# Post-norm transformer layer: causal attention, then a butterfly-weight GELU feed-forward

A Trainium2 kernel in raw Bass, and a series of changes to it. Each change is traced through the code, then its result is given.

The kernel runs 32 units, one per batch and head pair, each a window of 12 steps over query chunks and key tiles. Queries and keys are split into high and low float32r parts: `scores` multiplies `KHL` by `QH` and then `KH1` by `QL`, where `KH1` holds high keys beside ones and `QL` holds low queries beside a row with the negated maximum. The PE makes projections, scores, value products and transposes; ScalarE writes high parts and exponentials; VectorE writes low parts, maxima, residuals and normalisations; GpSimd masks, sets constants and composes the butterfly weights. The sync engine's DMAs duplicate halves (`copies`), place the maxima (`rows`) and spread the softmax inverses (`inverses`). Counting semaphores order the engines and DMAs, and a feed-forward pass over eight token groups follows the last window.

## The inputs

The reference program's inputs, by name, type and shape:

~~~text
L0_attn_x_BSE: float32 [4, 1024, 128]
L0_attn_w_q: float32 [128, 16, 64]
L0_attn_w_k: float32 [128, 16, 64]
L0_attn_w_v: float32 [128, 16, 64]
L0_attn_w_o: float32 [128, 16, 64]
L0_ffn_W_exp: float32 [128, 512]
L0_ffn_b_exp: float32 [512]
L0_ffn_up_weights: float32 [9, 256, 2, 2]
L0_ffn_up_bias: float32 [512]
L0_ffn_down_weights: float32 [9, 256, 2, 2]
L0_ffn_W_con: float32 [512, 128]
L0_ffn_b_con: float32 [128]
L0_ffn_down_bias: float32 [128]
~~~

## The kernel

This version passes the check below. Parts that the changes do not touch are left out, as marked.

~~~python
from contextlib import ExitStack
import concourse.bass as bass
from concourse import mybir
from concourse.alu_op_type import AluOpType as ALU
ACT = mybir.ActivationFunctionType
F32 = mybir.dt.float32
F32R = mybir.dt.float32r
AX_X = mybir.AxisListType.X
P = 128
B, S, D = 4, 1024, 128
H, K = 16, 64
PAIRS = H // 2
UNITS = B * PAIRS
TILES = S // P
CH = 512
CHUNKS = S // CH
TPC = CH // P
HID = 512
HT = HID // P
STAGES = 9
BLOCK_STAGES = 7
DOWN_LAG = 3
EPS = 1e-5
LOWEST = -3.0e38
STEPS = [(qc, kt) for qc in range(CHUNKS) for kt in range(TPC * (qc + 1))]
NS = len(STEPS)
START = [max(0, kt * P - qc * CH) for qc, kt in STEPS]
DIAG = [kt >= TPC * qc for qc, kt in STEPS]
ND = sum(DIAG)
SUMS = [(2 if START[s] else 1) if STEPS[s][1] == 1 else int(STEPS[s][1] > 1) for s in range(NS)]
NA = sum(SUMS)
PRING = 9
LAST_OF = [max(s for s in range(NS) if STEPS[s][0] == qc) for qc in range(CHUNKS)]
FIRST_OF = [min(s for s in range(NS) if STEPS[s][0] == qc) for qc in range(CHUNKS)]
def diags_until(s):
    return sum(DIAG[:s])
def adds_until(s):
    return sum(SUMS[:s]) if s >= 0 else -sum(SUMS[s:])
def adds_reading(s):
    return adds_until(s + 2 if STEPS[s][1] == 0 else s + 1)
PV_AFTER = {1: [-5, -4, -3, -2, -1], 8: [0, 1, 2, 3], 9: [4, 5, 6]}
PV_LEFT = [s + NS for ss in PV_AFTER.values() for s in ss if s < 0]
assert sorted(s % NS for ss in PV_AFTER.values() for s in ss) == list(range(NS))
MAXES = [("max", ((h, 0, 0), (h, 1, 0))) for h in range(2)]
# ... lines 45 to 49 left out
BETWEEN, BEHIND, LATE = range(3)
FILL = [[[], [], []] for _ in range(NS)]
# ... lines 52 to 62 left out
COMPOSE_AFTER = [4, 5, 9]
RECIP_AFTER = 2
SCALE_AFTER = 6
OUT_AT = ((11, 1), (11, 2))
FILLERS = [(s, place, f) for s in range(NS) for place in range(3) for f in FILL[s][place]]
EARLY = ("proj", 0, 0)
LAST_PROJ = ("proj", 1, 1)
assert sum(f[0] == "max" for _, _, f in FILLERS) == len(MAXES)
STAGE_UNIT = [1 + 5 * n // 3 for n in range(2 * STAGES + 1)]
COMPOSE = {}
# ... lines 73 to 77 left out
NWORK = 4
LAY_UNITS = TILES // 2
LAY_AT = (8, 2)
EARLY_GROUPS = 2 * (B - 1)
LAST_NORM_AT = (1, 1)
LAST_SCALE = 4
X1_AT = {("x1", g): (UNITS - 1, g + 2 + 4 * (g > 2), 2) for g in range(EARLY_GROUPS)} | {("w2", 0): (UNITS - 1, 11, 2)}
NORMALISE_AT = {t: ((t // TILES + 1) * PAIRS + 3 + t % TILES, 10) for t in range((B - 2) * TILES)}
NORMALISE_AT |= {t: ((B - 1) * PAIRS + 3 + t % TILES // 2, 9 + t % 2) for t in range((B - 2) * TILES, (B - 1) * TILES)}
DEVIATION_AT = {(b + 1) * PAIRS + 2: b for b in range(B - 1)}
OUT_BACK = {0: 1, 1: 2}
def unit_fillers(u):
    b, n = u // PAIRS, u % PAIRS
    rows = []
    for s, place, f in FILLERS:
        if f[0] == "norm":
            missing = u < 1
        elif f == EARLY:
            missing = u + 2 >= UNITS
        elif f[0] == "v":
            missing = u + 1 >= UNITS
        else:
            missing = u + 1 >= UNITS
        if not missing:
            rows.append(LAST_NORM_AT + (f,) if f[0] == "norm" and u == UNITS - 1 else (s, place, f))
    if u >= 2:
        rows.append(OUT_AT[u % 2] + (("out", u % 2, u - OUT_BACK[u % 2]),))
    rows += [(s, place, f) for f, (unit, s, place) in X1_AT.items() if unit == u]
    if 0 < b < B - 1 and n < LAY_UNITS:
        rows.append(LAY_AT + (("lay", b + 1, n),))
    return sorted(rows, key=lambda row: row[:2])
PREFETCH = [("proj", 0, 0), ("v", 0), ("proj", 1, 0), ("proj", 0, 1), ("v", 1), ("proj", 1, 1)] + MAXES + [("mt",), ("proj", 0, 0)]
# ... lines 110 to 118 left out
LAST_NORM, LAST_OUT = n, n + 1
def fillers_at(u, s, place):
    return [(f, n) for at, p, f, n in SCHEDULE[u] if (at, p) == (s, place)]
NSC = 2
# ... lines 123 to 136 left out
def post_norm_layer(nc, x, w_q, w_k, w_v, w_o, W_exp, b_exp, up_w, up_b, down_w, W_con, b_con, down_b, out):
    ctx = ExitStack()
    with ctx:
        def sb(name, shape, dt=F32):
            return ctx.enter_context(nc.sbuf_tensor(name, shape, dt))
        def sem(name):
            return ctx.enter_context(nc.semaphore(name))
        X = sb("X", [P, B * TILES, D])
        XTH = sb("XTH", [P, 2 * S], F32R)
        XTL = sb("XTL", [P, 2 * S], F32R)
        WQKV = sb("WQKV", [P, 3, H * K])
        WOT = sb("WOT", [P, PAIRS, D])
        OT = sb("OT", [P, 3, CHUNKS, CH])
        QH = sb("QH", [P, 2, 2, S], F32R)
        QL = sb("QL", [P, 2, 2, S], F32R)
        KHL = sb("KHL", [P, 2, 2, S], F32R)
        KH1 = sb("KH1", [P, 2, 2, S], F32R)
        PR = sb("PR", [P, PRING, 2, CH])
        SUM = sb("SUM", [P, 3, 2, CH])
        VLO = sb("VLO", [P, 4, TPC, 2 * K])
        VHI = sb("VHI", [P, 2, TPC, 2 * K])
        WST = sb("WST", [P, 2, 2, P], F32R)
        WSV = sb("WSV", [P, 2, 2 * P], F32R)
        CMASK = sb("CMASK", [P, CH])
        IDN = sb("IDN", [P, P])
        ONES = sb("ONES", [P, K])
        R0 = sb("R0", [P, CH])
        R = sb("R", [P, CHUNKS, CH])
        RCOL = sb("RCOL", [P, 2, 4 * CH // P])
        RROW = nc.dram_tensor("RROW", [2, CHUNKS * CH], F32, kind="Internal").ap()
        MP = sb("MP", [P, 2 * TILES, 2])
        NEGM = sb("NEGM", [P, P])
        NROW = sb("NROW", [2 * TILES, P], F32R)
        MV = sb("MV", [P, B * TILES, 2])
        BS = sb("BS", [P, TPC, 6])
        RSTD = sb("RSTD", [P, B * TILES])
        HALF = sb("HALF", [P, B * TILES])
        W1 = sb("W1", [P, HID])
        SW = sb("SW", [P, 2 * HID])
        W2 = sb("W2", [P, HT, D])
        BC = sb("BC", [P, D])
# ... lines 178 to 180 left out
        BLOCKS = R[0:HT, 0, 0:P]
# ... lines 182 to 185 left out
        outer_w = [w_raw[0:1, 3072 + i * S:3072 + (i + 1) * S] for i in range(STAGES - BLOCK_STAGES)]
        fly = SUM[:, :, :, :].rearrange("p a h c -> p (a h c)")
        block_scratch, row_scratch = fly[0:HT, 0:2 * P], fly[0:1, 0:2 * HID]
        down_row = w_raw[:, 2560:2560 + D]
        BROW = R0[0:1, :]
        w2t = W2[:, :, :].rearrange("p t d -> p (t d)")
        x1T = [WQKV[:, g // 2, g % 2 * CH:(g % 2 + 1) * CH] for g in range(EARLY_GROUPS)]
        G = [w_raw[:, i * HT * CH:(i + 1) * HT * CH].rearrange("p (t c) -> p t c", t=HT) for i in range(DOWN_LAG + 1)]
        SC = [ctx.enter_context(nc.psum_tensor(f"SC{i}", [P, CH], F32)) for i in range(NSC)]
        O = [ctx.enter_context(nc.psum_tensor(f"O{i}", [P, CH], F32)) for i in range(2)]
        WORK = [ctx.enter_context(nc.psum_tensor(f"WORK{i}", [P, CH], F32)) for i in range(NWORK)]
        in_x, in_w = [sem("in_x0"), sem("in_x1")], sem("in_w")
        in_exp, in_wo, in_con, in_b, in_bc = sem("in_exp"), sem("in_wo"), sem("in_con"), sem("in_b"), sem("in_bc")
# ... lines 199 to 215 left out
        recip_landed, inverse_landed = sem("recip_landed"), sem("inverse_landed")
        negm_made, nrow_made, m_landed = sem("negm_made"), sem("nrow_made"), sem("m_landed")
        scores_ready, exp_done, mask_done = sem("scores_ready"), sem("exp_done"), sem("mask_done")
        pv_done, add_done, o_free = sem("pv_done"), sem("add_done"), sem("o_free")
        h1_added, stats_made = sem("h1_added"), sem("stats_made")
        x1_made, x1t_made, x1t_copied = sem("x1_made"), sem("x1t_made"), sem("x1t_copied")
        hid_ready, gelu_done, y_ready, h2_made = sem("hid_ready"), sem("gelu_done"), sem("y_ready"), sem("h2_made")
        out_made, out_stored = sem("out_made"), sem("out_stored")
        EXP_CREDIT, PV_CREDIT, ADD_CREDIT, O_CREDIT = NSC, PRING, PRING + 2, 2
        LAY = [("x", g) for g in range(2 * CHUNKS)] + [("wo", g) for g in range(CHUNKS)] + [("con", 0)]
        def lays_after(n):
            return [CHUNKS + (n - 8) // 2] if n >= 8 and n % 2 == 0 and CHUNKS + (n - 8) // 2 < len(LAY) else []
        assert CHUNKS + (len(PREFETCH) - 9) // 2 >= len(LAY)
# ... lines 229 to 234 left out
        def tokens_of(u):
            return u // PAIRS % 2 * S
        def v_units(u):
            return (u + 1, 4, 0) if u % 2 else (u, 2, TPC)
        def values(u, kt):
            return VLO[:, u % 4, kt, :] if kt < TPC else VHI[:, u % 2, kt - TPC, :]
        def keys_of(part, qt):
            lo = part * CH
            return lo, min(CH, (qt + 1) * P - lo)
        def ones_sums(unit, qc):
            return SUM[:, (unit * CHUNKS + qc) % 3, :, :]
        def attended(pair, qc):
            return OT[:, pair % 3, qc, :]
        def prob(unit, s, n=None):
            qc, kt = STEPS[s]
            n = CH - START[s] if n is None else n
            return PR[:, (unit * NS + s) % PRING, :, 0:n]
        block = ctx.enter_context(nc.Block())
        @block.sync
        def _(sp):
            sp.dma_start(X[:, 0:TILES, :], x_tiles[:, 0:TILES, :]).then_inc(in_x[0], 16)
            for n, w in enumerate((w_q, w_k, w_v)):
                sp.dma_start(WQKV[:, n, :], w.rearrange("e h k -> e (h k)")).then_inc(in_w, 16)
            sp.dma_start(BLOCKS, b_exp.rearrange("(a n) -> a n", a=HT)).then_inc(in_b, 16)
            sp.dma_start(up_b_row, up_b.rearrange("(a n) -> a n", a=1)).then_inc(in_b, 16)
            sp.dma_start(W1[:, :], W_exp).then_inc(in_exp, 16)
            def stage_weights(n):
                if n > 0:
                    sp.wait_ge(composed, 3 * n)
                w, st = (up_w, n) if n < STAGES else (down_w, 2 * STAGES - 1 - n)
                src = w[st:st + 1].rearrange("a k i o -> a (k i o)").broadcast_to([P, 2 * HID])
                sp.dma_start(SW[:, :], src).then_inc(stage_in, 16)
            for st in range(STAGES):
                w = up_w[st:st + 1].rearrange("s k i o -> s (k i o)")
                if st < BLOCK_STAGES:
                    sp.dma_start(inner_w[st], w.rearrange("s (a n) -> (s a) n", a=HT)).then_inc(in_rows, 16)
                else:
                    sp.dma_start(outer_w[st - BLOCK_STAGES], w).then_inc(in_rows, 16)
            sp.dma_start(X[:, TILES:, :], x_tiles[:, TILES:, :]).then_inc(in_x[1], 16)
            def copies(unit):
                par = unit % 2
                A, Bh = slice(0, K), slice(K, P)
                for c in range(CHUNKS):
                    cols = slice(c * CH, (c + 1) * CH)
                    sp.wait_ge(qk_hi, (unit * 2 * CHUNKS + (2 * c + 1)))
                    for h, src, dst in ((0, A, Bh), (1, Bh, A)):
                        sp.dma_start(QH[dst, par, h, cols].bitcast(F32), QH[src, par, h, cols].bitcast(F32))\
                            .then_inc(dup_landed[c], 16)
                    sp.wait_ge(qk_hi, (unit * 2 * CHUNKS + (2 * c + 2)))
                    for h, half in ((0, A), (1, Bh)):
                        sp.dma_start(KH1[A, par, h, cols].bitcast(F32), KHL[half, par, h, cols].bitcast(F32))\
                            .then_inc(dup_landed[c], 16)
            def rows(unit):
                par = unit % 2
                sp.wait_ge(nrow_made, (unit + 1))
                dst = QL[K:K + 1, par, :, :].rearrange("a h (t c) -> a (h t) c", t=TILES)
                sp.dma_start(dst.bitcast(F32), NROW[:, :].bitcast(F32)).then_inc(m_landed, 16)
            def inverses(unit):
                sp.wait_ge(sums_out, unit + 1)
                sp.dma_start(RCOL[:, 0, :], R0[0:P:P // 4, :].rearrange("a (p e) -> a p e", p=P // 4)).then_inc(sums_landed, 16)
                sp.wait_ge(recip_made, unit + 1)
                sp.wait_ge(o_free, unit * CHUNKS + O_CREDIT)
                sp.dma_start(RROW.rearrange("h (p e) -> (h p) e", p=K), RCOL[:, 1, :]).then_inc(recip_landed, 16)
                sp.wait_ge(recip_landed, unit * 16 + 16)
                for h in range(2):
                    sp.dma_start(R[h * K:(h + 1) * K, :, :].rearrange("p q c -> p (q c)"),
                                 RROW[h:h + 1, :].broadcast_to([K, CHUNKS * CH])).then_inc(inverse_landed, 16)
# ... lines 302 to 315 left out
                if u + 1 < UNITS:
                    rows(u + 1)
                for n in range(2 * STAGES):
                    if STAGE_UNIT[n] - 1 == u:
                        stage_weights(n)
            inverses(UNITS - 1)
            sp.wait_ge(m_landed, 16 * UNITS)
            for c in range(CHUNKS):
                sp.wait_ge(dup_landed[c], 64 * UNITS)
            for g in range(B * CHUNKS):
                sp.wait_ge(out_made, (g + 1) * TPC)
                sp.dma_start(out_tiles[:, g * TPC:(g + 1) * TPC, :],
                             X[:, g * TPC:(g + 1) * TPC, :]).then_inc(out_stored, 16)
            sp.wait_ge(out_stored, 16 * B * CHUNKS)
        @block.gpsimd
        def _(pool):
            nc.gpsimd.memset(IDN[:], 0.0).then_inc(pool_self, 1)
            nc.gpsimd.memset(CMASK[:], 0.0).then_inc(pool_self, 1)
            pool.wait_ge(pool_self, 1)
            nc.gpsimd.affine_select(out=IDN[:], in_=IDN[:], compare_op=ALU.not_equal, fill=1.0, base=0,
                                    pattern=[[-1, P]], channel_multiplier=1).then_inc(idn_set, 1)
            pool.wait_ge(pool_self, 2)
            nc.gpsimd.affine_select(out=CMASK[:, CH - P:], in_=CMASK[:, CH - P:], compare_op=ALU.is_ge, fill=LOWEST,
                                    base=0, pattern=[[-1, P]], channel_multiplier=1).then_inc(consts_set, 1)
            nc.gpsimd.memset(ONES[:], 1.0).then_inc(consts_set, 1)
            nc.gpsimd.memset(HALF[:], -0.5).then_inc(half_set, 1)
            pool.wait_ge(half_set, 1)
            nc.gpsimd.memset(KH1[K:P, :, :, :].bitcast(F32), 1.0).then_inc(ones_rows_set, 1)
            pool.wait_ge(ones_rows_set, 1)
            pool.sem_inc(add_done, ADD_CREDIT)
            pool_n = 2
            pool.wait_ge(in_b, 32)
            pool.wait_ge(in_rows, 16 * STAGES)
            for st in range(STAGES):
                y, scratch, w = (BLOCKS, block_scratch, inner_w[st]) if st < BLOCK_STAGES else \
                    (BROW, row_scratch, outer_w[st - BLOCK_STAGES])
                if st == BLOCK_STAGES:
                    pool.sem_inc(blocks_done, 1)
                    pool.wait_ge(brow_in, 16)
                for part in range(3):
                    butterfly_op(nc.gpsimd, y, scratch, w, st, True, part).then_inc(pool_self, 1)
                    pool_n += 1
                    if part > 0:
                        pool.wait_ge(pool_self, pool_n)
            nc.gpsimd.tensor_tensor(BROW[:, :], BROW[:, :], up_b_row, ALU.add).then_inc(brow_made, 1)
            fill = nc.gpsimd.to_reg(0.0)
            def mask(unit, s):
                if not DIAG[s]:
                    return
                pool.wait_ge(exp_done, (unit * (2 * NS) + (2 * s + 2 + EXP_CREDIT)))
                pool.sem_inc(pool_passed, 1)
                tri = prob(unit, s, P)
                nc.gpsimd.affine_select(out=tri, in_=tri, compare_op=ALU.is_ge, fill=fill, base=0,
                                        pattern=[[0, 2], [1, P]], channel_multiplier=-1).then_inc(mask_done, 1)
# ... lines 370 to 389 left out
            def compose(n):
                st, part = n // 3, n % 3
                if n == 0:
                    pool.wait_ge(in_exp, 16)
                if n == 3 * STAGES:
                    pool.wait_ge(laid_copied, len(LAY))
                if part == 0:
                    pool.wait_ge(stage_in, 16 * (st + 1))
                if n > 0 and part != 1:
                    pool.wait_ge(composed, n)
                y, stage = (W1[:, :], st) if st < STAGES else (w2t, 2 * STAGES - 1 - st)
                butterfly_op(nc.gpsimd, y, None, SW[:, :], stage, st < STAGES, part).then_inc(composed, 1)
            deviations = [0]
            def deviation(lo, hi):
                rs = RSTD[:, lo:hi]
                nc.gpsimd.tensor_scalar(rs, MV[:, lo:hi, 1], EPS, None, ALU.add).then_inc(eps_added, 1)
                deviations[0] += 1
                pool.wait_ge(eps_added, deviations[0])
                nc.gpsimd.tensor_tensor(rs, rs, HALF[:, 0:hi - lo], ALU.pow).then_inc(rstd_made, 1)
# ... lines 409 to 427 left out
        def _(pe):
            def lay(n):
                what, g = LAY[n]
                if what == "x":
                    pe.wait_ge(in_x[g >= CHUNKS], 16)
                    tiles = [X[:, g * TPC + i, :] for i in range(TPC)]
                elif what == "wo":
                    pe.wait_ge(in_wo, 16)
                    tiles = [wo_nat[:, (g * TPC + i) * P:(g * TPC + i + 1) * P] for i in range(TPC)]
                else:
                    pe.wait_ge(in_con, 16)
                    tiles = [wcon_nat[:, i, :] for i in range(HT)]
                if n >= 4:
                    pe.wait_ge(laid_copied, n - 3)
                for i, tile in enumerate(tiles):
                    t = nc.tensor.transpose(lay_banks[n % 4][:, i * P:(i + 1) * P], tile, IDN[:])
                t.then_inc(laid_made, 1)
# ... lines 445 to 447 left out
            def take_work(at):
                if at >= NWORK:
                    pe.wait_ge(work_free[at % NWORK], at // NWORK)
                return WORK[at % NWORK]
            def evacuated(at):
                pe.wait_ge(work_free[at % NWORK], (at // NWORK + 1))
            def filler(u, f, at):
# ... lines 455 to 505 left out
                elif f[0] == "w2":
                    pe.wait_ge(composed, 6 * STAGES)
                    for i in range(HT):
                        t = nc.tensor.transpose(w[:, i * P:(i + 1) * P], w2t[:, i * P:(i + 1) * P], IDN[:])
                else:
                    norm(w, u - 1)
                    return
                t.then_inc(work_ready, 1)
            def norm(w, unit):
                pe.wait_ge(add_done, (unit + 1) * NA + ADD_CREDIT)
                M = P // 4
                for h in range(2):
                    for qc in range(CHUNKS):
                        at_row = (h * CHUNKS + qc) * M
                        t = nc.tensor.matmul(w[at_row:at_row + M, :], ONES[:, 0:M], ones_sums(unit, qc)[:, h, :],
                                             start=True, stop=True)
                t.then_inc(work_ready, 1)
            def scores(unit, s):
                qc, kt = STEPS[s]
                par = unit % 2
                q0, n = qc * CH + START[s], CH - START[s]
                for h in range(2):
                    use = 2 * s + h
                    dst = SC[use % NSC][:, 0:n]
                    pe.wait_ge(exp_done, unit * 2 * NS + use + 1)
                    nc.tensor.matmul(dst, KHL[:, par, h, kt * P:(kt + 1) * P], QH[:, par, h, q0:q0 + n],
                                     start=True, stop=False)
                    if s == 0 and h == 0:
                        pe.wait_ge(m_landed, (unit + 1) * 16)
                    nc.tensor.matmul(dst, KH1[:, par, h, kt * P:(kt + 1) * P], QL[:, par, h, q0:q0 + n],
                                     start=False, stop=True).then_inc(scores_ready, 1)
                    if h == 0:
                        fill(unit, s, BETWEEN)
            def fill(u, s, place):
                for f, n in fillers_at(u, s, place):
                    filler(u, f, n)
# ... lines 542 to 555 left out
            def window(u):
                for s in range(NS):
                    scores(u, s)
                    fill(u, s, BEHIND)
                    for ps in PV_AFTER.get(s, []):
                        if ps >= 0:
                            pv(u, ps)
                        elif u > 0:
                            pv(u - 1, NS + ps)
                    fill(u, s, LATE)
# ... lines 566 to 571 left out
            pe.wait_ge(brow_made, 1)
            pe.wait_ge(laid_copied, len(LAY) - 3)
            for i in range(HT):
                t = nc.tensor.matmul(lay_banks[len(LAY) % 4][:, i:i + 1], BROW[:, i * P:(i + 1) * P], ONES[0:1, 0:1],
                                     start=True, stop=True)
            t.then_inc(laid_made, 1)
            pe.wait_ge(ones_rows_set, 1)
            pe.wait_ge(laid_copied, len(LAY) + 1)
            for u in range(UNITS):
                window(u)
            for s in PV_LEFT:
                pv(UNITS - 1, s)
            norm(take_work(LAST_NORM), UNITS - 1)
            pe.wait_ge(exp_done, UNITS * 2 * NS + EXP_CREDIT)
            def transpose_x1(g):
                for i in range(TPC):
                    pe.wait_ge(x1_made, g * TPC + i + 1)
                    t = nc.tensor.transpose(O[g % 2][:, i * P:(i + 1) * P], X[:, g * TPC + i, :], IDN[:])
                t.then_inc(x1t_made, 1)
            def up(g):
                pe.wait_ge(x1t_copied, g + 1)
                for t_ in range(HT):
                    if g == 0 and t_ >= 2:
                        evacuated(LAST_NORM - 3 + t_)
                    if g > 0:
                        pe.wait_ge(gelu_done, (g - 1) * HT + t_ + 1)
                    nc.tensor.matmul(hid_banks[t_], W1[:, t_ * P:(t_ + 1) * P], x1T[g % EARLY_GROUPS], start=True,
                                     stop=True).then_inc(hid_ready, 1)
            def down(g):
                pe.wait_ge(gelu_done, (g + 1) * HT)
                if g < 2:
                    evacuated(LAST_OUT + g)
                    evacuated(NUMBER[UNITS - 1, ("w2", 0)])
                else:
                    pe.wait_ge(h2_made, g - 1)
                for i in range(TPC):
                    for t_ in range(HT):
                        t = nc.tensor.matmul(y_banks[g % 2][:, i * P:(i + 1) * P], G[g % (DOWN_LAG + 1)][:, t_, i * P:(i + 1) * P],
                                             W2[:, t_, :], start=t_ == 0, stop=t_ == HT - 1)
                t.then_inc(y_ready, 1)
# ... lines 612 to 623 left out
        def _(act):
            def hi(dst, src):
                return nc.scalar.activation(dst, src, ACT.Copy)
            def stage_weights(unit):
                col = unit % PAIRS * P
                hi(WST[:, 0, :, :], WQKV[:, 0:2, col:col + P]).then_inc(weights_hi, 1)
            def stage_v_weights(unit):
                col = unit % PAIRS * P
                hi(WSV[:, 0, :], WQKV[:, 2, col:col + 2 * P]).then_inc(v_weights_hi, 1)
            nc.scalar.preload_act_table_set("natural_log_exp_and_others")
            def lay(n):
                act.wait_ge(laid_made, n + 1)
                hi(XTH[:, n * CH:(n + 1) * CH], lay_banks[n % 4]).then_inc(xt_hi, 1)
            for n in range(CHUNKS):
                lay(n)
            act.wait_ge(in_w, 48)
            stage_weights(0)
            stage_v_weights(0)
            def evacuate(u, f, at):
                w, free = WORK[at % NWORK], work_free[at % NWORK]
                if f[0] in ("max", "mt", "out", "x1", "w2"):
                    return
                act.wait_ge(work_ready, at + 1)
                if f[0] == "proj":
                    _, n, c = f
                    nxt = (u + 1 + (f == EARLY)) % 2
                    cols = slice(c * CH, (c + 1) * CH)
                    T = QH if n == 0 else KHL
                    hi(T[0:K, nxt, 0, cols], w[0:K, :])
                    hi(T[K:P, nxt, 1, cols], w[K:P, :]).then_inc(qk_hi, 1)
                elif f[0] == "v":
                    unit, slots, tile = v_units(u)
                    if f[1] == 0 and u > 0:
                        act.wait_ge(pv_done, (u - u % 2) * NS + PV_CREDIT)
                    V = VHI if tile else VLO
                    dst = V[:, unit % slots:unit % slots + 2, 2 * f[1]:2 * f[1] + 2, :].rearrange("p u t k -> p t u k")
                    hi(dst, w[:, :].rearrange("p (t u k) -> p t u k", t=2, u=2)).then_inc(free, 1)
                elif f[0] == "lay":
                    lo = f[1] % 2 * S + f[2] * 2 * P
                    hi(XTH[:, lo:lo + 2 * P], w[:, 0:2 * P]).then_inc(xt_hi, 1)
                else:
                    act.wait_ge(sums_landed, (u - 1) * 16 + 16)
                    nc.scalar.activation(R0[:, :], w[:, :], ACT.Copy).then_inc(sums_out, 1)
                    act.wait_ge(sums_out, u)
                    act.sem_inc(free, 1)
            def exp(unit, s, h):
                qc, kt = STEPS[s]
                n, use = CH - START[s], 2 * s + h
                act.wait_ge(scores_ready, (unit * (2 * NS) + (use + 1)))
                if h == 0:
                    before, back = (s - PRING, 0) if s >= PRING else (s - PRING + NS, -NA)
                    act.wait_ge(pv_done, (unit * (NS) + (s + 1 - PRING + PV_CREDIT)))
                    act.wait_ge(add_done, (unit * (NA) + (adds_reading(before) + back + ADD_CREDIT)))
                nc.scalar.activation(prob(unit, s)[:, h, :], SC[use % NSC][:, 0:n], ACT.Exp,
                                     scale=K ** -0.5).then_inc(exp_done, 1)
            def staged(u, f):
                if f == LAST_PROJ:
                    stage_weights(u + 2)
                if f == ("v", 1) and u % 2 == 0 and u + 2 < UNITS:
                    stage_v_weights(u + 2)
            act.wait_ge(rows_set, 1)
            for n, f in enumerate(PREFETCH):
                evacuate(-2 if n == 0 else -1, f, n)
                for job in lays_after(n):
                    if LAY[job][0] == "x":
                        lay(job)
                staged(-1, f)
            for u in range(UNITS):
                for s in range(NS):
                    exp(u, s, 0)
                    for place in range(3):
                        for f, n in fillers_at(u, s, place):
                            evacuate(u, f, n)
                            if f != LAST_PROJ or u + 2 < UNITS:
                                staged(u, f)
                        if place == BETWEEN:
                            exp(u, s, 1)
            evacuate(UNITS, ("norm", 1), LAST_NORM)
            for g in range(B * CHUNKS):
                for t_ in range(HT):
                    act.wait_ge(hid_ready, g * HT + t_ + 1)
                    if t_ == 0 and g > DOWN_LAG:
                        act.wait_ge(y_ready, g - DOWN_LAG)
                    nc.scalar.activation(G[g % (DOWN_LAG + 1)][:, t_, :], hid_banks[t_], ACT.Gelu,
                                         bias=BIAS1[:, t_:t_ + 1]).then_inc(gelu_done, 1)
        @block.vector
        def _(dve):
            links = [0]
            def link(op):
                links[0] += 1
                op.then_inc(dve_self, 1)
                dve.wait_ge(dve_self, links[0])
            def lo(dst, src, hi_part):
                return nc.vector.tensor_tensor(dst, src, hi_part.bitcast(F32), ALU.subtract)
            nc.vector.memset(QL[K:P, :, :, :].bitcast(F32), 0.0)
            nc.vector.memset(NEGM[:], 0.0)
            nc.vector.memset(MP[:], LOWEST).then_inc(rows_set, 1)
            def lay(n):
                what, g = LAY[n]
                bank = lay_banks[n % 4]
                if what == "x":
                    dve.wait_ge(xt_hi, n + 1)
                    op = lo(XTL[:, g * CH:(g + 1) * CH], bank, XTH[:, g * CH:(g + 1) * CH])
                else:
                    dve.wait_ge(laid_made, n + 1)
                    if what == "wo":
                        op = nc.vector.tensor_copy(WOT[:, g * TPC:(g + 1) * TPC, :],
                                                   bank.rearrange("p (t d) -> p t d", t=TPC))
                    else:
                        op = nc.vector.tensor_copy(w2t, bank)
                op.then_inc(laid_copied, 1)
# ... lines 735 to 737 left out
            def stage_low(unit):
                col = unit % PAIRS * P
                dve.wait_ge(weights_hi, unit + 1)
                lo(WST[:, 1, :, :], WQKV[:, 0:2, col:col + P], WST[:, 0, :, :]).then_inc(weights_lo, 1)
            def stage_v_low(unit):
                col = unit % PAIRS * P
                dve.wait_ge(v_weights_hi, unit // 2 + 1)
                lo(WSV[:, 1, :], WQKV[:, 2, col:col + 2 * P], WSV[:, 0, :]).then_inc(v_weights_lo, 1)
            stage_low(0)
            stage_v_low(0)
            for cr, n in ((exp_done, EXP_CREDIT), (pv_done, PV_CREDIT), (o_free, O_CREDIT)):
                dve.sem_inc(cr, n)
            def consume(u, f, at):
                w = WORK[at % NWORK]
                free = work_free[at % NWORK]
                if f[0] == "proj":
# ... lines 754 to 756 left out
                    done = {(0, 0): 1, (1, 0): 2, (0, 1): 3, (1, 1): 4}[(n, c)]
                    dve.wait_ge(qk_hi, unit * 4 + done)
                    cols = slice(c * CH, (c + 1) * CH)
                    A, Bh = slice(0, K), slice(K, P)
                    if n == 0:
                        lo(QL[A, nxt, 0, cols], w[A, :], QH[A, nxt, 0, cols])
                        op = lo(QL[A, nxt, 1, cols], w[Bh, :], QH[Bh, nxt, 1, cols])
                    else:
                        lo(KHL[Bh, nxt, 0, cols], w[A, :], KHL[A, nxt, 0, cols])
                        op = lo(KHL[A, nxt, 1, cols], w[Bh, :], KHL[Bh, nxt, 1, cols])
                    op.then_inc(free, 1)
                elif f[0] == "max":
                    pieces = f[1]
                    dve.wait_ge(work_ready, at + 1)
                    at_col = 0
                    for h, qt, part in pieces:
# ... lines 773 to 782 left out
                    if f == MAXES[-1]:
                        dve.wait_ge(free, at // NWORK + 1)
                        nc.vector.tensor_reduce(NEGM[:, 0:2 * TILES], MP[:, :, :], AX_X, ALU.max,
                                                negate=True).then_inc(negm_made, 1)
                elif f[0] == "mt":
                    dve.wait_ge(work_ready, at + 1)
                    if u >= 0:
                        dve.wait_ge(m_landed, (u + 1) * 16)
                    nc.vector.tensor_copy(NROW[:, :], w[0:2 * TILES, 0:P]).then_inc(nrow_made, 1)
                    dve.wait_ge(nrow_made, u + 2)
                    dve.sem_inc(free, 1)
                elif f[0] == "lay":
                    dve.wait_ge(xt_hi, 2 * CHUNKS + (f[1] - 2) * LAY_UNITS + f[2] + 1)
                    at_tok = f[1] % 2 * S + f[2] * 2 * P
                    lo(XTL[:, at_tok:at_tok + 2 * P], w[:, 0:2 * P], XTH[:, at_tok:at_tok + 2 * P]).then_inc(free, 1)
                elif f[0] == "out":
                    _, qc, last = f
                    first = last // PAIRS * TILES + qc * TPC
                    dve.wait_ge(work_ready, at + 1)
                    xs = X[:, first:first + TPC, :]
                    nc.vector.tensor_tensor(xs, w[:, :].rearrange("p (t d) -> p t d", t=TPC), xs, ALU.add).then_inc(free, 1)
                    if last % PAIRS < PAIRS - 1:
                        return
                    dve.wait_ge(free, at // NWORK + 1)
                    for t in range(first, first + TPC):
                        nc.vector.bn_stats(BS[:, t - first, :], X[:, t, :]).then_inc(h1_added, 1)
                    dve.wait_ge(h1_added, first + TPC)
                    for t in range(first, first + TPC):
                        nc.vector.bn_aggr(MV[:, t, :], BS[:, t - first, :]).then_inc(stats_made, 1)
                elif f[0] == "x1":
                    g = f[1]
                    dve.wait_ge(work_ready, at + 1)
                    nc.vector.tensor_copy(x1T[g], w[:, :]).then_inc(x1t_copied, 1)
                    dve.wait_ge(x1t_copied, g + 1)
                    dve.sem_inc(free, 1)
                    add_bc(g)
                elif f[0] == "w2":
                    dve.wait_ge(work_ready, at + 1)
                    nc.vector.tensor_copy(w2t, w[:, :]).then_inc(free, 1)
            def add_bc(g):
                xs = X[:, g * TPC:(g + 1) * TPC, :]
                bc = BC[:, :].rearrange("p (a d) -> p a d", a=1).broadcast_to([P, TPC, D])
                link(nc.vector.tensor_tensor(xs, xs, bc, ALU.add))
            def normalise_tile(t, done):
                nc.vector.tensor_scalar(X[:, t, :], X[:, t, :], MV[:, t, 0:1], RSTD[:, t:t + 1],
                                        ALU.subtract, ALU.mult).then_inc(done, 1)
            def normalise(g, done):
                for t in range(g * TPC, (g + 1) * TPC):
                    normalise_tile(t, done)
            def recip(unit):
                dve.wait_ge(sums_landed, unit * 16 + 32)
                nc.vector.reciprocal(RCOL[:, 1, :], RCOL[:, 0, :]).then_inc(recip_made, 1)
            def scale(unit):
                dve.wait_ge(inverse_landed, unit * 32 + 32)
                for qc in range(CHUNKS):
                    nc.vector.tensor_tensor(attended(unit, qc), O[qc][:, :], R[:, qc, :], ALU.mult).then_inc(o_free, 1)
            def window(u):
                for s in range(NS):
                    for at, _, f, n in SCHEDULE[u]:
                        if at != s:
                            continue
                        if f[0] != "v" and f[0] != "norm":
                            consume(u, f, n)
                        if f == MAXES[0] and u + 2 < UNITS:
                            stage_low(u + 2)
                        if f == MAXES[6] and u % 2 == 0 and u + 2 < UNITS:
                            stage_v_low(u + 2)
                    if s == RECIP_AFTER and u > 0:
                        recip(u - 1)
                    if s == (SCALE_AFTER if u < UNITS - 1 else LAST_SCALE) and u > 0:
                        scale(u - 1)
                    for t, when in NORMALISE_AT.items():
                        if when == (u, s):
                            dve.wait_ge(rstd_made, t // TILES + 1)
                            normalise_tile(t, x1_made)
            dve.wait_ge(consts_set, 1)
# ... lines 859 to 864 left out
                    stage_low(1)
            dve.wait_ge(in_bc, 32)
            nc.vector.tensor_tensor(BC[:, :], BC[:, :], down_row, ALU.add).then_inc(bc_made, 1)
            dve.wait_ge(laid_made, len(LAY) + 1)
            nc.vector.tensor_copy(BIAS1[:, :], lay_banks[len(LAY) % 4][:, 0:HT]).then_inc(laid_copied, 1)
            def copy_x1t(g):
                dve.wait_ge(x1t_made, g - EARLY_GROUPS + 1)
                dve.wait_ge(hid_ready, (g - EARLY_GROUPS + 1) * HT)
                nc.vector.tensor_copy(x1T[g % EARLY_GROUPS], O[g % 2][:, :]).then_inc(x1t_copied, 1)
                add_bc(g)
            dve.wait_ge(bc_made, 1)
            for u in range(UNITS):
                window(u)
            recip(UNITS - 1)
            scale(UNITS - 1)
            for qc in range(CHUNKS):
                consume(UNITS + qc, ("out", qc, UNITS - 1), LAST_OUT + qc)
            def residual(g):
                dve.wait_ge(y_ready, g + 1)
                xs = X[:, g * TPC:(g + 1) * TPC, :]
                nc.vector.tensor_tensor(xs, y_banks[g % 2][:, :].rearrange("p (t d) -> p t d", t=TPC), xs,
                                        ALU.add).then_inc(h2_made, 1)
                dve.wait_ge(h2_made, g + 1)
                for i in range(TPC):
                    nc.vector.bn_stats(BS[:, i, :], X[:, g * TPC + i, :]).then_inc(h1_added, 1)
                dve.wait_ge(h1_added, (B * CHUNKS + g + 1) * TPC)
                for i in range(TPC):
                    nc.vector.bn_aggr(MV[:, g * TPC + i, :], BS[:, i, :]).then_inc(stats_made, 1)
            def result(g):
                dve.wait_ge(rstd_made, B + g + 1)
                normalise(g, out_made)
            dve.wait_ge(rstd_made, B)
            for g in range(EARLY_GROUPS, B * CHUNKS):
                normalise(g, x1_made)
            for g in range(B * CHUNKS):
                residual(g)
                if g > 0:
                    result(g - 1)
                if g + EARLY_GROUPS < B * CHUNKS:
                    copy_x1t(g + EARLY_GROUPS)
            result(B * CHUNKS - 1)
_INS = ["L0_attn_x_BSE", "L0_attn_w_q", "L0_attn_w_k", "L0_attn_w_v", "L0_attn_w_o", "L0_ffn_W_exp", "L0_ffn_b_exp",
        "L0_ffn_up_weights", "L0_ffn_up_bias", "L0_ffn_down_weights", "L0_ffn_W_con", "L0_ffn_b_con",
        "L0_ffn_down_bias"]
_OUTS = [((B, S, D), "float32")]
def kernel(**inputs):
# ... lines 911 to 916 left out
    for name in _INS:
        a = _np.ascontiguousarray(inputs[name])
        arrays[f"in_{name}_dram"] = a
        args.append(nc.dram_tensor(f"in_{name}_dram", a.shape, _mybir.dt.from_np(a.dtype), kind="ExternalInput").ap())
    for i, (shape, dtype) in enumerate(_OUTS):
        dt = _mybir.dt.from_np(_np.dtype(dtype))
        args.append(nc.dram_tensor(f"out_{i}_dram", shape, dt, kind="ExternalOutput").ap())
# ... lines 924 to 928 left out
~~~

## The check

Each version is built for the chip and then run in the instruction-level simulator with its race detector on. The run must end, and the outputs must be finite and agree with the reference within bounds. A version can fail by a data race (a PSUM bank conflict among them), a semaphore race, a deadlock, NaN or inf, wrong values, a read of memory that it has not written, or a refusal by the build. The simulator fills memory that was never written with NaN and refuses most reads of bytes that still belong to an earlier tile.

## Change 1, to the kernel above

~~~diff
--- before.py
+++ after.py
@@ -282,13 +282,15 @@
                             .then_inc(dup_landed[c], 16)
                     sp.wait_ge(qk_hi, (unit * 2 * CHUNKS + (2 * c + 2)))
                     for h, half in ((0, A), (1, Bh)):
-                        sp.dma_start(KH1[A, par, h, cols].bitcast(F32), KHL[half, par, h, cols].bitcast(F32))\
+                        sp.dma_start(KH1[half, par, h, cols].bitcast(F32), KHL[half, par, h, cols].bitcast(F32))\
                             .then_inc(dup_landed[c], 16)
             def rows(unit):
                 par = unit % 2
                 sp.wait_ge(nrow_made, (unit + 1))
-                dst = QL[K:K + 1, par, :, :].rearrange("a h (t c) -> a (h t) c", t=TILES)
-                sp.dma_start(dst.bitcast(F32), NROW[:, :].bitcast(F32)).then_inc(m_landed, 16)
+                for h in range(2):
+                    row = K if h == 0 else 0
+                    dst = QL[row:row + 1, par, h, :].rearrange("a (t c) -> a t c", t=TILES)
+                    sp.dma_start(dst.bitcast(F32), NROW[h * TILES:(h + 1) * TILES, :].bitcast(F32)).then_inc(m_landed, 16)
             def inverses(unit):
                 sp.wait_ge(sums_out, unit + 1)
                 sp.dma_start(RCOL[:, 0, :], R0[0:P:P // 4, :].rearrange("a (p e) -> a p e", p=P // 4)).then_inc(sums_landed, 16)
@@ -319,7 +321,7 @@
                     if STAGE_UNIT[n] - 1 == u:
                         stage_weights(n)
             inverses(UNITS - 1)
-            sp.wait_ge(m_landed, 16 * UNITS)
+            sp.wait_ge(m_landed, 32 * UNITS)
             for c in range(CHUNKS):
                 sp.wait_ge(dup_landed[c], 64 * UNITS)
             for g in range(B * CHUNKS):
@@ -340,8 +342,10 @@
             nc.gpsimd.memset(ONES[:], 1.0).then_inc(consts_set, 1)
             nc.gpsimd.memset(HALF[:], -0.5).then_inc(half_set, 1)
             pool.wait_ge(half_set, 1)
-            nc.gpsimd.memset(KH1[K:P, :, :, :].bitcast(F32), 1.0).then_inc(ones_rows_set, 1)
+            nc.gpsimd.memset(KH1[K:P, :, 0, :].bitcast(F32), 1.0).then_inc(ones_rows_set, 1)
             pool.wait_ge(ones_rows_set, 1)
+            nc.gpsimd.memset(KH1[0:K, :, 1, :].bitcast(F32), 1.0).then_inc(ones_rows_set, 1)
+            pool.wait_ge(ones_rows_set, 2)
             pool.sem_inc(add_done, ADD_CREDIT)
             pool_n = 2
             pool.wait_ge(in_b, 32)
@@ -531,7 +535,7 @@
                     nc.tensor.matmul(dst, KHL[:, par, h, kt * P:(kt + 1) * P], QH[:, par, h, q0:q0 + n],
                                      start=True, stop=False)
                     if s == 0 and h == 0:
-                        pe.wait_ge(m_landed, (unit + 1) * 16)
+                        pe.wait_ge(m_landed, (unit + 1) * 32)
                     nc.tensor.matmul(dst, KH1[:, par, h, kt * P:(kt + 1) * P], QL[:, par, h, q0:q0 + n],
                                      start=False, stop=True).then_inc(scores_ready, 1)
                     if h == 0:
@@ -715,7 +719,8 @@
                 dve.wait_ge(dve_self, links[0])
             def lo(dst, src, hi_part):
                 return nc.vector.tensor_tensor(dst, src, hi_part.bitcast(F32), ALU.subtract)
-            nc.vector.memset(QL[K:P, :, :, :].bitcast(F32), 0.0)
+            nc.vector.memset(QL[K:P, :, 0, :].bitcast(F32), 0.0)
+            nc.vector.memset(QL[0:K, :, 1, :].bitcast(F32), 0.0)
             nc.vector.memset(NEGM[:], 0.0)
             nc.vector.memset(MP[:], LOWEST).then_inc(rows_set, 1)
             def lay(n):
@@ -760,7 +765,7 @@
                     A, Bh = slice(0, K), slice(K, P)
                     if n == 0:
                         lo(QL[A, nxt, 0, cols], w[A, :], QH[A, nxt, 0, cols])
-                        op = lo(QL[A, nxt, 1, cols], w[Bh, :], QH[Bh, nxt, 1, cols])
+                        op = lo(QL[Bh, nxt, 1, cols], w[Bh, :], QH[Bh, nxt, 1, cols])
                     else:
                         lo(KHL[Bh, nxt, 0, cols], w[A, :], KHL[A, nxt, 0, cols])
                         op = lo(KHL[A, nxt, 1, cols], w[Bh, :], KHL[Bh, nxt, 1, cols])
@@ -787,7 +792,7 @@
                 elif f[0] == "mt":
                     dve.wait_ge(work_ready, at + 1)
                     if u >= 0:
-                        dve.wait_ge(m_landed, (u + 1) * 16)
+                        dve.wait_ge(m_landed, (u + 1) * 32)
                     nc.vector.tensor_copy(NROW[:, :], w[0:2 * TILES, 0:P]).then_inc(nrow_made, 1)
                     dve.wait_ge(nrow_made, u + 2)
                     dve.sem_inc(free, 1)
~~~

The change moves head 1's high keys in KH1 and low queries in QL to partitions K:P, puts its ones and max row in the lower half, and doubles the counts of ones_rows_set and m_landed. Two things are to be checked: whether head 1's halves of KH1 and QL match row for row in scores, and whether both KH1 memsets are ordered before the PE's first read.

For `h` = 1, `half` is `Bh`, so the DMA in `copies` puts high key j in partition 64 + j of `KH1`, and `lo(QL[Bh, nxt, 1, cols], w[Bh, :], QH[Bh, nxt, 1, cols])` puts low query j in the same partition of `QL`. Partitions 0 to 63 hold ones against zeros, except row 0, where `rows` places `NROW` rows 8 to 15. `rows` waits for `nrow_made`, which VectorE increments behind its memsets and unit 0's projections; the Trainium skill's PSUM page calls that queue strict FIFO. Two DMAs of 16 meet `pe.wait_ge(m_landed, (unit + 1) * 32)`. All 128 partitions match.

`pe.wait_ge(ones_rows_set, 1)` can pass after the first memset alone. Before it, the PE passes `pe.wait_ge(brow_made, 1)`, and GpSimd issues the instruction that increments `brow_made` behind `pool.wait_ge(ones_rows_set, 2)`. Both memsets have finished before `scores` reads. They cover `K:P` of head 0 and `0:K` of head 1, and `copies` writes the opposite halves.

Verdict: it passes the check.

Result: the version passed the check.

## Change 2, on top of change 1

This one passes the check and is taken as given; later changes start from it.

~~~diff
--- before.py
+++ after.py
@@ -579,7 +579,7 @@
                 t = nc.tensor.matmul(lay_banks[len(LAY) % 4][:, i:i + 1], BROW[:, i * P:(i + 1) * P], ONES[0:1, 0:1],
                                      start=True, stop=True)
             t.then_inc(laid_made, 1)
-            pe.wait_ge(ones_rows_set, 1)
+            pe.wait_ge(ones_rows_set, 2)
             pe.wait_ge(laid_copied, len(LAY) + 1)
             for u in range(UNITS):
                 window(u)
~~~

## Change 3, on top of change 2

~~~diff
--- before.py
+++ after.py
@@ -765,7 +765,7 @@
                     A, Bh = slice(0, K), slice(K, P)
                     if n == 0:
                         lo(QL[A, nxt, 0, cols], w[A, :], QH[A, nxt, 0, cols])
-                        op = lo(QL[Bh, nxt, 1, cols], w[Bh, :], QH[Bh, nxt, 1, cols])
+                        op = lo(QL[A, nxt, 1, cols], w[Bh, :], QH[Bh, nxt, 1, cols])
                     else:
                         lo(KHL[Bh, nxt, 0, cols], w[A, :], KHL[A, nxt, 0, cols])
                         op = lo(KHL[A, nxt, 1, cols], w[Bh, :], KHL[Bh, nxt, 1, cols])
~~~

The change makes consume write head 1's low queries to QL[A, nxt, 1, cols] instead of QL[Bh, nxt, 1, cols]. Two things are to be checked: whether all rows of QL[K:P, par, 1, :] that scores reads have been written and match KH1, and whether row 0 of QL for head 1 holds the NROW values, with its writers ordered, when scores reads it.

`scores` multiplies `KH1[:, par, h, kt * P:(kt + 1) * P]` by `QL[:, par, h, q0:q0 + n]` over all 128 partitions. For head 1 in `QL`, the memset covers `QL[0:K, :, 1, :]`, `rows` writes row 0, and the changed `lo` writes `QL[A, nxt, 1, cols]`. All three lie in partitions 0 to 63. In the version it starts from, partitions 64 to 127 were filled by this `lo`, opposite the high keys that `copies` puts in `KH1[K:P, par, 1, :]`. In `scores(0, 0)` the head 0 matmul is whole, and the head 1 matmul then reads 64 unwritten partitions.

Row 0 receives the memset, then `lo`, both on VectorE's strict FIFO queue ahead of the `NROW` copy that increments `nrow_made`. `rows` waits for that, and the PE waits for 32 on `m_landed`, so the row holds its `NROW` values. Rows 1 to 63, however, hold low queries against ones instead of zeros. That second fault gives wrong sums, which show only in the outputs; the unwritten read stops the run first.

Verdict: it reads memory that it has not written, or goes out of bounds.

Result: the version read memory that it had not written, or went out of bounds.

~~~text
RuntimeError: Attempt to read data for sbuf tensor QL (id: 13) accessed memory that's partially uninitialized
~~~

## Change 4, on top of change 2

~~~diff
--- before.py
+++ after.py
@@ -321,7 +321,7 @@
                     if STAGE_UNIT[n] - 1 == u:
                         stage_weights(n)
             inverses(UNITS - 1)
-            sp.wait_ge(m_landed, 32 * UNITS)
+            sp.wait_ge(m_landed, 16 * UNITS)
             for c in range(CHUNKS):
                 sp.wait_ge(dup_landed[c], 64 * UNITS)
             for g in range(B * CHUNKS):
~~~

The change lowers the sync engine's wait on m_landed after the last inverses from 32 * UNITS to 16 * UNITS. Two things are to be checked: whether every DMA issued by rows is known to have landed before the kernel ends, and whether every access to QL and NROW that must follow those DMAs is ordered by a wait other than this one.

`rows` issues two DMAs of 16 for each of 32 units, so all have landed when `m_landed` is 1024; the lowered wait asks for 512. It stands behind `inverses(UNITS - 1)`, whose `sp.wait_ge(sums_out, unit + 1)` needs 32. ScalarE's last such increment, in `evacuate(UNITS, ("norm", 1), LAST_NORM)`, waits for the PE's `norm(take_work(LAST_NORM), UNITS - 1)`, issued after `window(31)`. There `scores(31, 0)` waited for (31 + 1) * 32 = 1024. The Trainium skill's TensorE page has matmuls complete in program order, so every DMA has landed before the sync engine reaches this line.

The PE's reads of `QL` are held by `pe.wait_ge(m_landed, (unit + 1) * 32)`, both DMAs of that unit. `NROW` is rewritten in the `"mt"` branch behind `dve.wait_ge(m_landed, (u + 1) * 32)`. The next unit's DMAs need the `nrow_made` that follows, so no later increment can fill an earlier count. `lo` writes `A` for head 0 and `Bh` for head 1, clear of rows `K` and 0. Each ordering rests on these waits.

Verdict: it passes the check.

Result: the version passed the check.
